# A change to a kernel

A Trainium2 kernel in Tile for eight cores. Each change is traced through the code before it is run; then its result is given, and at the end why.

## The inputs

From the reference program:

~~~python
kernel_name = 'mk_prb_d1_jaxref_r4_c28868'
~~~

The reference program's inputs, by name, type and shape, before any split over the cores:

~~~text
L0_attn_x: bfloat16 [4, 512, 512]
L0_attn_Wq: bfloat16 [512, 512]
L0_attn_bq: bfloat16 [512]
L0_attn_Wk: bfloat16 [512, 512]
L0_attn_bk: bfloat16 [512]
L0_attn_Wv: bfloat16 [512, 512]
L0_attn_bv: bfloat16 [512]
L0_attn_Wo: bfloat16 [512, 512]
L0_attn_bo: bfloat16 [512]
L0_ffn_gate_cp: bfloat16 [8134]
L0_ffn_up_cp: bfloat16 [8134]
L0_ffn_down_cp: bfloat16 [8134]
~~~

## The kernel

This version passes the check below.

~~~python
import numpy as np
import ml_dtypes
import concourse.bass as bass
from concourse import mybir
from concourse.libnrt import ArmIdentity, get_dma_mask_from_physical
BF = mybir.dt.bfloat16
F32 = mybir.dt.float32
I32 = mybir.dt.int32
AF = mybir.ActivationFunctionType
OP = mybir.AluOpType
ET = mybir.EngineType
AX = mybir.AxisListType
NCTRL = 8134
NB, BQ, NTAP = 52, 20, 6
KR = BQ * NTAP
XW = 1033
PADL = 8
SAFE = 60.0
GROUPS = [list(range(8))]
NARM = 128
KOFF = [0, 512, 896, 1152]
def input_shard_spec():
    return {
        "L0_attn_x": (("core_b", "hbm"), None, None),
        "L0_attn_Wq": (None, "core_a"),
        "L0_attn_Wk": (None, "core_a"),
        "L0_attn_Wv": (None, "core_a"),
        "L0_attn_Wo": ("core_a", None),
        "L0_attn_bq": ("core_a",),
        "L0_attn_bk": ("core_a",),
        "L0_attn_bv": ("core_a",),
    }
def _xq(ql):
    return (ql // 140) * 139 + ql % 140
def _spline_tables():
    n = 2048 * 512
    t = np.linspace(0.0, NCTRL - 1.0, n, dtype=np.float64)
    i = np.clip(np.floor(t).astype(np.int64), 0, NCTRL - 2)
    f = (t - i).astype(np.float32).astype(np.float64)
    f2, f3 = f * f, f * f * f
    co = np.stack([0.5 * (-f + 2 * f2 - f3), 0.5 * (2 - 5 * f2 + 3 * f3),
                   0.5 * (f + 4 * f2 - 3 * f3), 0.5 * (-f2 + f3)])
    idx = np.stack([np.clip(i + k, 0, NCTRL - 1) for k in (-1, 0, 1, 2)])
    nt = np.zeros((8, BQ, NTAP, NB, 128), np.float64)
    base = []
    ql = np.arange(1024)
    x = _xq(ql)
    pp = np.arange(128)
    for c in range(8):
        s = (1024 * c + ql)[:, None] * 128 + pp[None, :]
        ix = idx[:, s] - x[None, :, None]
        lo = int(ix.min())
        assert ix.max() - lo < NTAP, (c, lo, ix.max())
        base.append(lo)
        for k in range(4):
            np.add.at(nt, (c, (ql % BQ)[:, None], ix[k] - lo, (ql // BQ)[:, None], pp[None, :]), co[k][s])
    assert min(base) + PADL >= 0
    assert max(base) + NTAP + XW <= NCTRL + 64
    return nt.reshape(8, KR, NB * 128).astype(ml_dtypes.bfloat16), base
def _attn_tables():
    slope = 2.0 ** (-0.5 * (np.arange(16) + 1))
    out = np.zeros((8, 128, 56), np.float32)
    p = np.arange(128)
    for c in range(8):
        half = c // 4
        cf = 1.0 / 16 if half else 1.0
        for j in range(8):
            for kt in range(4):
                out[c, :, j * 4 + kt] = slope[half * 8 + j] * (kt * 128 + p - 511.0)
        for g in range(2):
            out[c, :, 32 + g] = (1.0 / np.sqrt(32.0)) / slope[g * 4 + p // 32]
        for qt in range(4):
            out[c, :, 36 + qt * 4:40 + qt * 4] = cf * (384 - 128 * qt)
        out[c, :, 52] = cf
    return out
def _shift_tables():
    out = np.zeros((8, 128, 512), np.float32)
    q = np.arange(512)
    r = np.arange(128) % 32
    for c in range(8):
        cf = 1.0 / 16 if c // 4 else 1.0
        out[c] = np.where(r[:, None] == 0, -cf * (q[None, :] - 511.0), (q[None, :] % 128) // 4 == r[:, None] - 1)
    return out.astype(ml_dtypes.bfloat16)
def _const_tables():
    out = np.zeros((128, 128 + BQ * 2 + 128 + 256 + 96), np.float32)
    out[:, 0:128] = np.eye(128)
    for r in range(KR):
        out[r, 128 + r // NTAP] = 1.0
        out[r, 128 + BQ + r // NTAP] = 0.5
    out[:, 168:296] = 1.0
    a = np.arange(128)
    r = a % 32
    out[:, 296:424] = np.where(r[:, None] == 0, 1.0, np.where(a[None, :] >= 4 * r[:, None], -30000.0, 0.0))
    out[:, 424:552] = (a[:, None] // 4 == r[None, :] - 1) & (r[None, :] > 0)
    m = np.arange(32) % 4
    own = (a[:, None] // 32 == m[None, :]).astype(np.float32)
    for g in range(2):
        out[:, 552 + 32 * g:584 + 32 * g] = own * 2.0 ** -(g * 4.0 + m + 1)
    out[:, 616:648] = own
    return out.astype(ml_dtypes.bfloat16)
def kernel(tc, ins, outs):
    nc = tc.nc
    x_d = ins["L0_attn_x"]
    wq_d, wk_d, wv_d, wo_d = (ins["L0_attn_W" + s] for s in "qkvo")
    bq_d, bk_d, bv_d, bo_d = (ins["L0_attn_b" + s] for s in "qkvo")
    cps = [ins["L0_ffn_%s_cp" % s] for s in ("gate", "up", "down")]
    out_d = outs[0].rearrange("b s d -> (b s) d")
    nt_np, base = _spline_tables()
    NTD = nc.inline_tensor(nt_np, name="spline_nt")
    ATD = nc.inline_tensor(_attn_tables(), name="attn_tab")
    STD = nc.inline_tensor(_shift_tables(), name="shift_tab")
    CTD = nc.inline_tensor(_const_tables(), name="const_tab")
    for c in range(8):
        assert (c * 65066 + 371) // 64 == base[c] + PADL
    sb = tc.sbuf_pool(name="sb", bufs=1)
    psA = tc.psum_pool(name="psA", bufs=4)
    psF = tc.psum_pool(name="psF", bufs=2)
    psC = tc.psum_pool(name="psC", bufs=2)
    dr = tc.tile_pool(name="dr", bufs=1, space=bass.MemoryType.DRAM)
    wk = tc.sbuf_pool(name="wkp", bufs=3)
    with sb as sb, psA as psA, psF as psF, psC as psC, dr as dr, wk as wkp, tc.manual_schedule():
        def bankA(name):
            return psA.tile([128, 512], F32, name=name, tag="A")
        def bankF(name):
            return psF.tile([128, 512], F32, name=name, tag="F")
        def bankC(name):
            return psC.tile([128, 512], F32, name=name, tag="C")
        cpad = dr.tile([PADL + 3 * NCTRL + 64], BF, name="cpad")
        def cpd(w):
            return dict(out=cpad[PADL + w * NCTRL:PADL + (w + 1) * NCTRL].rearrange("(a b) -> a b", a=14), in_=cps[w][:].rearrange("(a b) -> a b", a=14))
        x_sb = sb.tile([128, 4, 512], BF, name="x_sb")
        xr = x_d[0].rearrange("(t p) f -> p t f", p=128)
        nc.sync.dma_start(out=x_sb[:, 0:2, :], in_=xr[:, 0:2, :])
        nc.scalar.dma_start(out=x_sb[:, 2:4, :], in_=xr[:, 2:4, :])
        nc.sync.dma_start(**cpd(0))
        nc.scalar.dma_start(**cpd(1))
        nc.gpsimd.dma_start(**cpd(2))
        nc.gpsimd.dma_start(out=cpad[0:PADL].unsqueeze(0), in_=cps[0][0:PADL].unsqueeze(0))
        nc.gpsimd.dma_start(out=cpad[PADL + 3 * NCTRL:PADL + 3 * NCTRL + 64].unsqueeze(0), in_=cps[0][0:64].unsqueeze(0))
        ct = sb.tile([128, 648], BF, name="ct")
        nc.sync.dma_start(out=ct[:], in_=CTD[:])
        ident, rmask, rmaskh, ones = ct[:, 0:128], ct[0:KR, 128:148], ct[0:KR, 148:168], ct[:, 168:296]
        augd, mpat = ct[:, 296:424], ct[:, 424:552]
        hsq, hsk = [ct[:, 552:584], ct[:, 584:616]], ct[:, 616:648]
        pid = nc.sync.partition_id()
        wsb = {}
        for nm_, d in (("q", wq_d), ("k", wk_d), ("v", wv_d)):
            wsb[nm_] = sb.tile([128, 4, 256], BF, name="w" + nm_)
            nc.scalar.dma_start(out=wsb[nm_][:], in_=d[:].rearrange("(c p) n -> p c n", p=128))
        at = sb.tile([128, 56], F32, name="at")
        nc.sync.dma_start(out=at[:], in_=ATD[bass.ds(pid, 1), :, :].rearrange("a p f -> (a p) f"))
        bqk = sb.tile([128, 4], BF, name="bqk")
        nc.gpsimd.dma_start(out=bqk[:, 0:2], in_=bq_d[:].rearrange("(g p) -> p g", p=128))
        nc.gpsimd.dma_start(out=bqk[:, 2:4], in_=bk_d[:].rearrange("(g p) -> p g", p=128))
        cpb = sb.tile([KR, 3, XW], BF, name="cpb")
        off = nc.sync.snap((pid * 65066 + 371) // 64)
        for w in range(3):
            srcw = cpad[bass.ds(off + w * NCTRL, XW)]
            srcw = bass.AP(tensor=srcw.tensor, offset=srcw.offset, ap=[[0, BQ], [1, NTAP], [1, XW]])
            nc.sync.dma_start(out=cpb[:, w, :], in_=srcw)
        nt = sb.tile([KR, NB, 128], BF, name="nt")
        for a, b in ((0, 26), (26, 52)):
            nc.sync.dma_start(out=nt[:, a:b, :].rearrange("p a b -> p (a b)"),
                              in_=NTD[bass.ds(pid, 1), :, a * 128:b * 128].rearrange("a p f -> (a p) f"))
        bvb = sb.tile([128, 256], BF, name="bvb")
        nc.gpsimd.dma_start(out=bvb[:], in_=bv_d[:].unsqueeze(0).to_broadcast([128, 256]))
        nm = sb.tile([128, 2, 512], BF, name="nm")
        nc.sync.dma_start(out=nm[:], in_=STD[bass.ds(pid, 1), :, :].rearrange("a p f -> p a f").to_broadcast([128, 2, 512]))
        bob = sb.tile([128, 512], BF, name="bob")
        nc.sync.dma_start(out=bob[:], in_=bo_d[:].unsqueeze(0).to_broadcast([128, 512]))
        wo = sb.tile([128, 2, 512], BF, name="wo")
        nc.sync.dma_start(out=wo[:], in_=wo_d[:].rearrange("(g p) n -> p g n", p=128))
        pidv = nc.vector.partition_id()
        halfv = pidv // 4
        gu = [sb.tile([128, 4, 1024], BF, name="gu%d" % i) for i in range(2)]
        dw = sb.tile([128, 8, 512], BF, name="dw")
        rb = [sb.tile([128, 512], BF, name="rb%d" % i) for i in range(2)]
        ob = [sb.tile([128, 8, 512], BF, name="ob%d" % i) for i in range(2)]
        nc.vector.memset(ob[0][:].bitcast(F32), 0.0)
        nc.gpsimd.memset(ob[1][:].bitcast(F32), 0.0)
        wt = sb.tile([128, 512], F32, name="wt")
        nc.gpsimd.iota(wt[:], pattern=[[1, 512]], base=-511, channel_multiplier=0, allow_small_or_imprecise_dtypes=True)
        nc.gpsimd.affine_select(wt[:, 384:512], wt[:, 384:512], pattern=[[-1, 128]], compare_op=OP.is_ge, fill=-3e7, base=0, channel_multiplier=1)
        mh = sb.tile([128, 4], F32, name="mh")
        nc.gpsimd.memset(mh[:], -0.5)
        cc_cm = tc.collective(replica_groups=GROUPS, shared_outs=[gu[0][:], gu[1][:], dw[:], rb[0][:], rb[1][:], ob[0][:], ob[1][:]], sems=7)
        cc = cc_cm.__enter__()
        arms = {a.logical: a for a in (ArmIdentity(k, n=NARM) for k in range(NARM))}
        def mask(a, b):
            return get_dma_mask_from_physical(a.pa.phys, b.pa.phys)
        def bits(m):
            return bin(m).count("1")
        def send(arm, peer, dst, src, sem):
            cc.remote_dma(dst, src, remote_sem=sem, pid=peer.pa.pnc, routing_id=peer.pa.rid, dma_engine_mask=mask(arm, peer))
        st = sb.tile([128, 4, 6], F32, name="st")
        mv = sb.tile([128, 4, 2], F32, name="mv")
        ve = sb.tile([128, 4], F32, name="ve")
        rs = sb.tile([128, 4], F32, name="rs")
        xn = sb.tile([128, 4, 512], BF, name="xn")
        xnT = sb.tile([128, 4, 512], BF, name="xnT")
        for t2 in range(2):
            s = slice(2 * t2, 2 * t2 + 2)
            for t in range(2 * t2, 2 * t2 + 2):
                nc.vector.bn_stats(st[:, t, :], x_sb[:, t, :])
            for t in range(2 * t2, 2 * t2 + 2):
                nc.vector.bn_aggr(mv[:, t, :], st[:, t, :])
            nc.vector.tensor_scalar_add(ve[:, s], mv[:, s, 1], 1e-5)
            nc.gpsimd.tensor_tensor(rs[:, s], ve[:, s], mh[:, s], op=OP.pow)
            for t in range(2 * t2, 2 * t2 + 2):
                nc.vector.tensor_scalar(xn[:, t, :], x_sb[:, t, :], mv[:, t, 0:1], rs[:, t:t + 1], op0=OP.subtract, op1=OP.mult)
                tp = psF.tile([128, 4, 128], BF, name="tp", tag="F")
                for c in range(4):
                    nc.tensor.transpose(tp[:, c, :], xn[:, t, c * 128:(c + 1) * 128], ident)
                nc.scalar.copy(xnT[:, :, t * 128:(t + 1) * 128], tp[:])
        nc.gpsimd.tensor_scalar(wt[:], wt[:], at[:, 52:53], None, op0=OP.mult)
        bqf = sb.tile([128, 4], F32, name="bqf")
        nc.vector.tensor_copy(bqf[:], bqk[:])
        qT = sb.tile([128, 2, 512], BF, name="qT")
        kT = sb.tile([128, 2, 512], BF, name="kT")
        v = sb.tile([128, 4, 256], BF, name="v")
        R = sb.tile([KR, NB, 3, BQ], BF, name="R")
        wgu = sb.tile([128, 2, 2, 4, 128], BF, name="wgu")
        wd8 = sb.tile([128, 2, 4, 512], BF, name="wd8")
        M = sb.tile([128, 2, 4, 4], F32, name="M")
        Mt = sb.tile([128, 2, 4, 4, 32], BF, name="Mt")
        P = [sb.tile([128, 4, 1280], BF, name="P%d" % g) for g in range(2)]
        ctx = sb.tile([128, 2, 512], BF, name="ctx")
        def qk(g):
            pq = bankC("pq")
            for c in range(4):
                nc.tensor.matmul(pq[:], lhsT=wsb["q"][:, c, g * 128:(g + 1) * 128], rhs=xnT[:, c, :], start=c == 0, stop=c == 3)
            nc.vector.tensor_scalar(qT[:, g, :], pq[:], bqf[:, g:g + 1], at[:, 32 + g:33 + g], op0=OP.add, op1=OP.mult)
            pk = bankC("pk")
            for c in range(4):
                nc.tensor.matmul(pk[:], lhsT=wsb["k"][:, c, g * 128:(g + 1) * 128], rhs=xnT[:, c, :], start=c == 0, stop=c == 3)
            nc.scalar.activation(kT[:, g, :], pk[:], AF.Identity, bias=bqf[:, 2 + g:3 + g])
        def vv(t2):
            pv = psF.tile([128, 2, 256], F32, name="pv", tag="F")
            for tt in range(2):
                t = t2 * 2 + tt
                for c in range(4):
                    nc.tensor.matmul(pv[:, tt, :], lhsT=xnT[:, c, t * 128:(t + 1) * 128], rhs=wsb["v"][:, c, :], start=c == 0, stop=c == 3)
            nc.vector.tensor_tensor(v[:, t2 * 2:t2 * 2 + 2, :], pv[:], bvb[:].unsqueeze(1).to_broadcast([128, 2, 256]), op=OP.add)
        def masks(w):
            m = rmaskh if w == 2 else rmask
            i0 = cpb[:, w, 0:973].rearrange("p (g x) -> p g x", g=7)
            i0 = bass.AP(tensor=i0.tensor, offset=i0.offset, ap=[list(i0.ap[0]), [139, 7], [20, 7], [1, 20]])
            nc.vector.tensor_tensor(R[:, 0:49, w, :].rearrange("p (g b) q -> p g b q", g=7), i0,
                                    m.unsqueeze(1).unsqueeze(1).to_broadcast([KR, 7, 7, BQ]), op=OP.mult)
            nc.vector.tensor_tensor(R[:, 49:52, w, :], cpb[:, w, 973:1033].rearrange("p (b q) -> p b q", b=3),
                                    m.unsqueeze(1).to_broadcast([KR, 3, BQ]), op=OP.mult)
        def spline(bk):
            ps = (psF if bk % 2 else psC).tile([128, 3, 160], F32, name="ps", tag="F" if bk % 2 else "C")
            nq = 160 if bk < 6 else 64
            for b8 in range(8):
                b = bk * 8 + b8
                if b >= NB:
                    break
                m = min(BQ, nq - b8 * BQ)
                nc.tensor.matmul(ps[:, :, b8 * BQ:b8 * BQ + m], lhsT=nt[:, b, :], rhs=R[:, b, :, 0:m], start=True, stop=True)
            o0, no = bk * 40, nq // 4
            lo = o0
            while lo < o0 + no:
                hi = min(o0 + no, (lo // 128 + 1) * 128)
                nc.scalar.copy(wgu[:, lo // 128, :, :, lo % 128:lo % 128 + hi - lo],
                               ps[:, 0:2, (lo - o0) * 4:(hi - o0) * 4].rearrange("p w (o c) -> p w c o", c=4))
                lo = hi
            nh = nq // 16
            for h in range(2):
                nc.vector.tensor_copy(wd8[:, h, 0, :].rearrange("p (i o) -> p i o", i=8)[:, :, bk * 10:bk * 10 + nh],
                                      ps[:, 2, 0:nq].rearrange("p (o h i) -> p h i o", h=2, i=8)[:, h])
        def smax(g, qt):
            kw = (qt + 1) * 128
            s2 = [bankA("s2") for _ in range(4)]
            for h in range(4):
                r = slice(32 * h, 32 * h + 32)
                nc.tensor.matmul(s2[h][:, 0:kw], lhsT=qT[r, g, qt * 128:qt * 128 + 128], rhs=kT[r, g, 0:kw], start=True, stop=True)
            for h in range(4):
                junk = wkp.tile([128, 512], BF, name="junk")
                nc.vector.tensor_tensor_reduce(out=junk[:, 0:kw], in0=s2[h][:, 0:kw], in1=wt[:, 512 - kw:512], scale=1.0, scalar=-1e30,
                                               op0=OP.add, op1=OP.max, accum_out=M[:, g, qt, h:h + 1])
        def nmx(g):
            nc.vector.tensor_tensor(Mt[:, g, :, :, 0], at[:, 36:52].rearrange("p (a b) -> p a b", a=4), M[:, g], op=OP.subtract)
            tp = psA.tile([128, 4, 128], BF, name="tpm", tag="A")
            for qt in range(4):
                nc.tensor.transpose(tp[:, qt, :], Mt[:, g, qt].rearrange("p a b -> p (a b)"), ident)
            nc.vector.tensor_copy(nm[:, g, :], tp[:].rearrange("p a b -> p (a b)"))
        def sexp(g, kt):
            n = 512 - kt * 128
            s1 = [bankA("s1") for _ in range(4)]
            for h in range(4):
                r = slice(32 * h, 32 * h + 32)
                nc.tensor.matmul(s1[h][:, 0:n], lhsT=kT[r, g, kt * 128:kt * 128 + 128], rhs=qT[r, g, kt * 128:512], start=True, stop=False)
            for h in range(4):
                r = slice(32 * h, 32 * h + 32)
                nc.tensor.matmul(s1[h][:, 0:128], lhsT=augd[r, :], rhs=nm[r, g, kt * 128:kt * 128 + 128], start=False, stop=kt == 3)
            if kt < 3:
                for h in range(4):
                    r = slice(32 * h, 32 * h + 1)
                    nc.tensor.matmul(s1[h][:, 128:n], lhsT=ones[r, :], rhs=nm[r, g, kt * 128 + 128:512], start=False, stop=True, tile_position=(32 * h, 0))
            for h in range(4):
                j = g * 4 + h
                nc.scalar.activation(P[g][:, h, KOFF[kt]:KOFF[kt] + n], s1[h][:, 0:n], AF.Exp,
                                     bias=at[:, j * 4 + kt:j * 4 + kt + 1], scale=float(2.0 ** (-0.5 * (j + 1))))
            dg = P[g][:, :, KOFF[kt]:KOFF[kt] + 128]
            nc.gpsimd.affine_select(dg, dg, pattern=[[0, 4], [1, 128]], compare_op=OP.is_ge, fill=0.0, base=0, channel_multiplier=-1)
        pcl = {}
        def av(g, kt):
            n = 512 - kt * 128
            if kt == 0:
                pcl[g] = (bankC("pc"), bankC("pl"))
            pc, pl = pcl[g]
            for h in range(4):
                r = slice(32 * h, 32 * h + 32)
                nc.tensor.matmul(pc[r, kt * 128:512], lhsT=v[:, kt, (g * 4 + h) * 32:(g * 4 + h) * 32 + 32], rhs=P[g][:, h, KOFF[kt]:KOFF[kt] + n],
                                 start=kt == 0, stop=kt == 3)
            for h in range(4):
                r = slice(32 * h, 32 * h + 32)
                nc.tensor.matmul(pl[r, kt * 128:512], lhsT=ones[:, 0:32], rhs=P[g][:, h, KOFF[kt]:KOFF[kt] + n], start=kt == 0, stop=kt == 3)
        def ctxo(g):
            pc, pl = pcl[g]
            rl = wkp.tile([128, 512], F32, name="rl")
            nc.vector.reciprocal(rl[:], pl[:])
            nc.vector.tensor_tensor(ctx[:, g, 0:256], pc[:, bass.ds(256 - halfv * 256, 256)], rl[:, bass.ds(256 - halfv * 256, 256)], op=OP.mult)
            nc.vector.tensor_tensor(ctx[:, g, 256:512], pc[:, bass.ds(halfv * 256, 256)], rl[:, bass.ds(halfv * 256, 256)], op=OP.mult)
        def norms():
            sq = sb.tile([128, 2, 2, 512], BF, name="sq")
            nc.vector.tensor_tensor(sq[:, 0], qT[:], qT[:], op=OP.mult)
            nc.vector.tensor_tensor(sq[:, 1], kT[:], kT[:], op=OP.mult)
            pn = bankF("pn")
            for i in range(4):
                w, g = i // 2, i % 2
                nc.tensor.matmul(pn[32 * i:32 * i + 32, :], lhsT=hsk if w else hsq[g], rhs=sq[:, w, g, :], start=True, stop=True)
            mx = sb.tile([128, 1], BF, name="mx")
            nc.vector.reduce_max(mx[:], pn[:], axis=AX.X)
            return mx
        def flag(mx):
            pt = bankF("pt")
            nc.tensor.matmul(pt[0:1, 0:128], lhsT=mx[:], rhs=ident, start=True, stop=True)
            row = sb.tile([1, 128], F32, name="row")
            nc.vector.tensor_copy(row[:], pt[0:1, 0:128])
            bnd = sb.tile([1, 1], F32, name="bnd")
            jk = sb.tile([1, 64], F32, name="jk")
            nc.vector.tensor_tensor_reduce(out=jk[:], in0=row[:, 0:64], in1=row[:, 64:128], scale=1.0, scalar=0.0, op0=OP.mult, op1=OP.max, accum_out=bnd[:])
            fl = sb.tile([1, 1], I32, name="fl")
            nc.vector.tensor_scalar(fl[:], bnd[:], SAFE * SAFE, None, op0=OP.is_gt)
            return fl
        def true_max(fl):
            unsafe = nc.values_load(fl[0:1, 0:1], engines=(ET.PE, ET.DVE), min_val=0, max_val=1)
            with tc.If(unsafe == 1, preferred_fallthrough_block=False):
                nc.vector.tensor_copy(Mt[:].rearrange("p a b c d -> p (a b) (c d)"), mpat.unsqueeze(1).to_broadcast([128, 8, 128]))
                for g in range(2):
                    for qt in range(4):
                        smax(g, qt)
                    nmx(g)
        def sendgu(oh):
            for arm in tc.SwitchCoreId([ET.Pool], n=NARM):
                r = arm.logical % 8
                tot = 0
                for i in range(4):
                    peer = arms[arm.logical ^ i]
                    send(arm, peer, gu[oh][:, r % 4, :], wgu[:, oh].rearrange("p a b c -> p (a b c)"), cc.sems[oh])
                    tot += bits(mask(peer, arm))
                cc.wait_inc(cc.sems[oh], tot, acquire=[gu[oh][:]])
        it_sb = sb.tile([128, 8, 512], BF, name="it_sb")
        xo = sb.tile([128, 4, 512], BF, name="xo")
        xb = sb.tile([128, 2, 512], F32, name="xb")
        its = {}
        def ffn_g(it):
            oh, b = it // 4, it % 4
            pg = bankF("pg")
            for c in range(4):
                nc.tensor.matmul(pg[:], lhsT=gu[oh][:, b, c * 128:(c + 1) * 128], rhs=xo[:, c, :], start=c == 0, stop=c == 3)
            th = wkp.tile([128, 512], F32, name="th")
            nc.scalar.activation(th[:], pg[:], AF.Tanh, scale=0.5)
            sg = wkp.tile([128, 512], BF, name="sg")
            nc.vector.scalar_tensor_tensor(sg[:], th[:], 1.0, pg[:], op0=OP.add, op1=OP.mult)
            its[it] = sg
        def ffn_u(it):
            oh, b = it // 4, it % 4
            pu = bankF("pu")
            for c in range(4):
                nc.tensor.matmul(pu[:], lhsT=gu[oh][:, b, (4 + c) * 128:(5 + c) * 128], rhs=xo[:, c, :], start=c == 0, stop=c == 3)
            ub = wkp.tile([128, 512], BF, name="ub")
            nc.scalar.copy(ub[:], pu[:])
            nc.gpsimd.tensor_tensor(it_sb[:, it, :], its[it][:], ub[:], op=OP.mult)
        for w in range(3):
            masks(w)
        qk(0)
        qk(1)
        for bk in range(4):
            spline(bk)
        sendgu(0)
        mx = norms()
        for bk in range(4, 7):
            spline(bk)
        sendgu(1)
        fl = flag(mx)
        for h in range(2):
            nc.vector.tensor_copy(wd8[:, h, 1:4, :], wd8[:, h, 0, :].unsqueeze(1).to_broadcast([128, 3, 512]))
        inc = cc.remote_dma_broadcast_einops(dw[:], wd8[:].rearrange("p a b f -> p (a b) f"), remote_sem=cc.sems[2], rearrange="R p S f -> S p R f")
        cc.wait_inc(cc.sems[2], inc, acquire=[dw[:]])
        nc.vector.tensor_copy(xo[:, :, 0:256], xnT[:, :, bass.ds(256 - halfv * 256, 256)])
        nc.vector.tensor_copy(xo[:, :, 256:512], xnT[:, :, bass.ds(halfv * 256, 256)])
        vv(0)
        vv(1)
        true_max(fl)
        for i in range(8):
            sexp(i // 4, i % 4)
            ffn_g(i)
            if i:
                av((i - 1) // 4, (i - 1) % 4)
            if i == 4:
                ctxo(0)
            ffn_u(i)
        av(1, 3)
        ctxo(1)
        nc.vector.tensor_tensor(xb[:], x_sb[:, bass.ds(halfv * 2, 2), :], bob[:].unsqueeze(1).to_broadcast([128, 2, 512]), op=OP.add)
        part = sb.tile([128, 2, 512], BF, name="part")
        mine = [sb.tile([128, 512], BF, name="mine%d" % i) for i in range(2)]
        acc = [bankA("acc") for _ in range(4)]
        def down(tt):
            for k in range(8):
                oh, b = k // 4, k % 4
                ic = 2 * b + oh
                nc.tensor.matmul(acc[tt][:], lhsT=it_sb[:, k, tt * 128:(tt + 1) * 128], rhs=dw[:, :, ic * 64:(ic + 1) * 64], start=k == 0, stop=False)
        def oproj(tt):
            for g in range(2):
                nc.tensor.matmul(acc[tt][:], lhsT=ctx[:, g, tt * 128:(tt + 1) * 128], rhs=wo[:, g, :], start=False, stop=g == 1)
        def finish(tt):
            if tt < 2:
                nc.scalar.copy(part[:, tt, :], acc[tt][:])
                for arm in tc.SwitchCoreId([ET.Pool], n=NARM):
                    peer = arms[arm.logical ^ 4]
                    send(arm, peer, rb[tt][:], part[:, tt, :], cc.sems[3 + tt])
                    cc.wait_inc(cc.sems[3 + tt], bits(mask(peer, arm)), acquire=[rb[tt][:]])
            else:
                t = tt - 2
                nc.vector.tensor_tensor(xb[:, t, :], xb[:, t, :], rb[t][:], op=OP.add)
                nc.vector.tensor_tensor(mine[t][:], acc[tt][:], xb[:, t, :], op=OP.add)
                for arm in tc.SwitchCoreId([ET.Pool], n=NARM):
                    r = arm.logical % 8
                    root = arms[arm.logical - r]
                    send(arm, root, ob[t][:, (r % 4) * 2 + r // 4, :], mine[t][:], cc.sems[5 + t])
                    if r == 0:
                        cc.wait_inc(cc.sems[5 + t], sum(bits(mask(arms[arm.logical + k], root)) for k in range(8)), acquire=[ob[t][:]])
                nc.sync.dma_start(out=out_d.rearrange("(r t p) f -> p r t f", r=8, t=2)[:, :, t, :], in_=ob[t][:])
        down(0)
        down(1)
        oproj(0)
        finish(0)
        oproj(1)
        finish(1)
        for tt in (2, 3):
            down(tt)
            oproj(tt)
            finish(tt)
        cc_cm.__exit__(None, None, None)
~~~

## The check

Each version is built for the chip and then run in the instruction-level simulator with its race detector on. The run must end, and the outputs must be finite and agree with the reference within bounds. A version can fail by a data race, a semaphore race, a deadlock, NaN or inf, wrong values, a read of memory that it has not written, or a refusal by the build. The simulator fills memory that was never written with NaN and refuses most reads of bytes that still belong to an earlier tile. Tile gives a tile its slot at its first write; tiles of one tag take their slots in the order in which the code first writes them, while other ready work may be reordered; a deadlock over slots is found when the kernel is built.

## Change 1, to the kernel above

~~~diff
--- before.py
+++ after.py
@@ -128,6 +128,8 @@
         cpad = dr.tile([PADL + 3 * NCTRL + 64], BF, name="cpad")
         def cpd(w):
             return dict(out=cpad[PADL + w * NCTRL:PADL + (w + 1) * NCTRL].rearrange("(a b) -> a b", a=14), in_=cps[w][:].rearrange("(a b) -> a b", a=14))
+        warm = sb.tile([128, 512], BF, name="warm")
+        nc.vector.memset(warm[:], 0.0)
         x_sb = sb.tile([128, 4, 512], BF, name="x_sb")
         xr = x_d[0].rearrange("(t p) f -> p t f", p=128)
         nc.sync.dma_start(out=x_sb[:, 0:2, :], in_=xr[:, 0:2, :])
@@ -146,9 +148,8 @@
         wsb = {}
         for nm_, d in (("q", wq_d), ("k", wk_d), ("v", wv_d)):
             wsb[nm_] = sb.tile([128, 4, 256], BF, name="w" + nm_)
+        for nm_, d in (("q", wq_d), ("k", wk_d)):
             nc.scalar.dma_start(out=wsb[nm_][:], in_=d[:].rearrange("(c p) n -> p c n", p=128))
-        at = sb.tile([128, 56], F32, name="at")
-        nc.sync.dma_start(out=at[:], in_=ATD[bass.ds(pid, 1), :, :].rearrange("a p f -> (a p) f"))
         bqk = sb.tile([128, 4], BF, name="bqk")
         nc.gpsimd.dma_start(out=bqk[:, 0:2], in_=bq_d[:].rearrange("(g p) -> p g", p=128))
         nc.gpsimd.dma_start(out=bqk[:, 2:4], in_=bk_d[:].rearrange("(g p) -> p g", p=128))
@@ -159,32 +160,35 @@
             srcw = bass.AP(tensor=srcw.tensor, offset=srcw.offset, ap=[[0, BQ], [1, NTAP], [1, XW]])
             nc.sync.dma_start(out=cpb[:, w, :], in_=srcw)
         nt = sb.tile([KR, NB, 128], BF, name="nt")
-        for a, b in ((0, 26), (26, 52)):
+        def ntload(a, b):
             nc.sync.dma_start(out=nt[:, a:b, :].rearrange("p a b -> p (a b)"),
                               in_=NTD[bass.ds(pid, 1), :, a * 128:b * 128].rearrange("a p f -> (a p) f"))
+        ntload(0, 32)
+        at = sb.tile([128, 56], F32, name="at")
+        nc.sync.dma_start(out=at[:], in_=ATD[bass.ds(pid, 1), :, :].rearrange("a p f -> (a p) f"))
+        ntload(32, 52)
+        nc.sync.dma_start(out=wsb["v"][:], in_=wv_d[:].rearrange("(c p) n -> p c n", p=128))
+        nm = sb.tile([128, 2, 512], BF, name="nm")
+        nc.sync.dma_start(out=nm[:], in_=STD[bass.ds(pid, 1), :, :].rearrange("a p f -> p a f").to_broadcast([128, 2, 512]))
         bvb = sb.tile([128, 256], BF, name="bvb")
         nc.gpsimd.dma_start(out=bvb[:], in_=bv_d[:].unsqueeze(0).to_broadcast([128, 256]))
-        nm = sb.tile([128, 2, 512], BF, name="nm")
-        nc.sync.dma_start(out=nm[:], in_=STD[bass.ds(pid, 1), :, :].rearrange("a p f -> p a f").to_broadcast([128, 2, 512]))
         bob = sb.tile([128, 512], BF, name="bob")
         nc.sync.dma_start(out=bob[:], in_=bo_d[:].unsqueeze(0).to_broadcast([128, 512]))
         wo = sb.tile([128, 2, 512], BF, name="wo")
         nc.sync.dma_start(out=wo[:], in_=wo_d[:].rearrange("(g p) n -> p g n", p=128))
         pidv = nc.vector.partition_id()
         halfv = pidv // 4
+        def warmup(n):
+            wp = bankA("wp")
+            for _ in range(n):
+                nc.tensor.matmul(wp[:], lhsT=warm[:, 0:128], rhs=warm[:], start=True, stop=True)
         gu = [sb.tile([128, 4, 1024], BF, name="gu%d" % i) for i in range(2)]
         dw = sb.tile([128, 8, 512], BF, name="dw")
         rb = [sb.tile([128, 512], BF, name="rb%d" % i) for i in range(2)]
-        ob = [sb.tile([128, 8, 512], BF, name="ob%d" % i) for i in range(2)]
-        nc.vector.memset(ob[0][:].bitcast(F32), 0.0)
-        nc.gpsimd.memset(ob[1][:].bitcast(F32), 0.0)
-        wt = sb.tile([128, 512], F32, name="wt")
-        nc.gpsimd.iota(wt[:], pattern=[[1, 512]], base=-511, channel_multiplier=0, allow_small_or_imprecise_dtypes=True)
-        nc.gpsimd.affine_select(wt[:, 384:512], wt[:, 384:512], pattern=[[-1, 128]], compare_op=OP.is_ge, fill=-3e7, base=0, channel_multiplier=1)
+        ob = [sb.tile([128, 8, n], BF, name="ob%d" % i) for i, n in enumerate((512, 256, 256))]
         mh = sb.tile([128, 4], F32, name="mh")
         nc.gpsimd.memset(mh[:], -0.5)
-        cc_cm = tc.collective(replica_groups=GROUPS, shared_outs=[gu[0][:], gu[1][:], dw[:], rb[0][:], rb[1][:], ob[0][:], ob[1][:]], sems=7)
-        cc = cc_cm.__enter__()
+        warmup(13)
         arms = {a.logical: a for a in (ArmIdentity(k, n=NARM) for k in range(NARM))}
         def mask(a, b):
             return get_dma_mask_from_physical(a.pa.phys, b.pa.phys)
@@ -198,20 +202,27 @@
         rs = sb.tile([128, 4], F32, name="rs")
         xn = sb.tile([128, 4, 512], BF, name="xn")
         xnT = sb.tile([128, 4, 512], BF, name="xnT")
+        sl = [slice(0, 2), slice(2, 4)]
         for t2 in range(2):
-            s = slice(2 * t2, 2 * t2 + 2)
             for t in range(2 * t2, 2 * t2 + 2):
                 nc.vector.bn_stats(st[:, t, :], x_sb[:, t, :])
             for t in range(2 * t2, 2 * t2 + 2):
                 nc.vector.bn_aggr(mv[:, t, :], st[:, t, :])
-            nc.vector.tensor_scalar_add(ve[:, s], mv[:, s, 1], 1e-5)
-            nc.gpsimd.tensor_tensor(rs[:, s], ve[:, s], mh[:, s], op=OP.pow)
-            for t in range(2 * t2, 2 * t2 + 2):
-                nc.vector.tensor_scalar(xn[:, t, :], x_sb[:, t, :], mv[:, t, 0:1], rs[:, t:t + 1], op0=OP.subtract, op1=OP.mult)
-                tp = psF.tile([128, 4, 128], BF, name="tp", tag="F")
-                for c in range(4):
-                    nc.tensor.transpose(tp[:, c, :], xn[:, t, c * 128:(c + 1) * 128], ident)
-                nc.scalar.copy(xnT[:, :, t * 128:(t + 1) * 128], tp[:])
+            nc.vector.tensor_scalar_add(ve[:, sl[t2]], mv[:, sl[t2], 1], 1e-5)
+            nc.gpsimd.tensor_tensor(rs[:, sl[t2]], ve[:, sl[t2]], mh[:, sl[t2]], op=OP.pow)
+        for t in range(4):
+            nc.vector.tensor_scalar(xn[:, t, :], x_sb[:, t, :], mv[:, t, 0:1], rs[:, t:t + 1], op0=OP.subtract, op1=OP.mult)
+            tp = psF.tile([128, 4, 128], BF, name="tp", tag="F")
+            for c in range(4):
+                nc.tensor.transpose(tp[:, c, :], xn[:, t, c * 128:(c + 1) * 128], ident)
+            nc.scalar.copy(xnT[:, :, t * 128:(t + 1) * 128], tp[:])
+        for o in ob:
+            nc.gpsimd.memset(o[:].bitcast(F32), 0.0)
+        cc_cm = tc.collective(replica_groups=GROUPS, shared_outs=[gu[0][:], gu[1][:], dw[:], rb[0][:], rb[1][:]] + [o[:] for o in ob], sems=8)
+        cc = cc_cm.__enter__()
+        wt = sb.tile([128, 512], F32, name="wt")
+        nc.gpsimd.iota(wt[:], pattern=[[1, 512]], base=-511, channel_multiplier=0, allow_small_or_imprecise_dtypes=True)
+        nc.gpsimd.affine_select(wt[:, 384:512], wt[:, 384:512], pattern=[[-1, 128]], compare_op=OP.is_ge, fill=-3e7, base=0, channel_multiplier=1)
         nc.gpsimd.tensor_scalar(wt[:], wt[:], at[:, 52:53], None, op0=OP.mult)
         bqf = sb.tile([128, 4], F32, name="bqf")
         nc.vector.tensor_copy(bqf[:], bqk[:])
@@ -224,18 +235,18 @@
         M = sb.tile([128, 2, 4, 4], F32, name="M")
         Mt = sb.tile([128, 2, 4, 4, 32], BF, name="Mt")
         P = [sb.tile([128, 4, 1280], BF, name="P%d" % g) for g in range(2)]
-        ctx = sb.tile([128, 2, 512], BF, name="ctx")
+        ctx = sb.tile([128, 2, 2, 2, 128], BF, name="ctx")
         def qk(g):
-            pq = bankC("pq")
+            pq = (bankF if g else bankC)("pq")
             for c in range(4):
                 nc.tensor.matmul(pq[:], lhsT=wsb["q"][:, c, g * 128:(g + 1) * 128], rhs=xnT[:, c, :], start=c == 0, stop=c == 3)
             nc.vector.tensor_scalar(qT[:, g, :], pq[:], bqf[:, g:g + 1], at[:, 32 + g:33 + g], op0=OP.add, op1=OP.mult)
-            pk = bankC("pk")
+            pk = (bankF if g else bankC)("pk")
             for c in range(4):
                 nc.tensor.matmul(pk[:], lhsT=wsb["k"][:, c, g * 128:(g + 1) * 128], rhs=xnT[:, c, :], start=c == 0, stop=c == 3)
             nc.scalar.activation(kT[:, g, :], pk[:], AF.Identity, bias=bqf[:, 2 + g:3 + g])
         def vv(t2):
-            pv = psF.tile([128, 2, 256], F32, name="pv", tag="F")
+            pv = psC.tile([128, 2, 256], F32, name="pv", tag="C")
             for tt in range(2):
                 t = t2 * 2 + tt
                 for c in range(4):
@@ -250,7 +261,7 @@
             nc.vector.tensor_tensor(R[:, 49:52, w, :], cpb[:, w, 973:1033].rearrange("p (b q) -> p b q", b=3),
                                     m.unsqueeze(1).to_broadcast([KR, 3, BQ]), op=OP.mult)
         def spline(bk):
-            ps = (psF if bk % 2 else psC).tile([128, 3, 160], F32, name="ps", tag="F" if bk % 2 else "C")
+            ps = psA.tile([128, 3, 160], F32, name="ps", tag="A")
             nq = 160 if bk < 6 else 64
             for b8 in range(8):
                 b = bk * 8 + b8
@@ -317,12 +328,24 @@
             for h in range(4):
                 r = slice(32 * h, 32 * h + 32)
                 nc.tensor.matmul(pl[r, kt * 128:512], lhsT=ones[:, 0:32], rhs=P[g][:, h, KOFF[kt]:KOFF[kt] + n], start=kt == 0, stop=kt == 3)
-        def ctxo(g):
+        later = []
+        def drain(n):
+            for _ in range(min(n, len(later))):
+                later.pop(0)()
+        def ctxev(g):
             pc, pl = pcl[g]
-            rl = wkp.tile([128, 512], F32, name="rl")
-            nc.vector.reciprocal(rl[:], pl[:])
-            nc.vector.tensor_tensor(ctx[:, g, 0:256], pc[:, bass.ds(256 - halfv * 256, 256)], rl[:, bass.ds(256 - halfv * 256, 256)], op=OP.mult)
-            nc.vector.tensor_tensor(ctx[:, g, 256:512], pc[:, bass.ds(halfv * 256, 256)], rl[:, bass.ds(halfv * 256, 256)], op=OP.mult)
+            num = sb.tile([128, 512], F32, name="num%d" % g)
+            den = sb.tile([128, 512], F32, name="den%d" % g)
+            nc.scalar.copy(den[:], pl[:])
+            nc.scalar.copy(num[:], pc[:])
+            pcl[g] = (num, den)
+        def ctxo(g, t):
+            pc, pl = pcl[g]
+            c = slice(t * 128, (t + 1) * 128)
+            rl = wkp.tile([128, 128], F32, name="rl")
+            nc.vector.reciprocal(rl[:], pl[:, c])
+            po = 1 - halfv if t < 2 else halfv
+            nc.vector.tensor_tensor(ctx[:, g, t % 2, bass.ds(po, 1), :].rearrange("p a b -> p (a b)"), pc[:, c], rl[:], op=OP.mult)
         def norms():
             sq = sb.tile([128, 2, 2, 512], BF, name="sq")
             nc.vector.tensor_tensor(sq[:, 0], qT[:], qT[:], op=OP.mult)
@@ -362,28 +385,58 @@
                     send(arm, peer, gu[oh][:, r % 4, :], wgu[:, oh].rearrange("p a b c -> p (a b c)"), cc.sems[oh])
                     tot += bits(mask(peer, arm))
                 cc.wait_inc(cc.sems[oh], tot, acquire=[gu[oh][:]])
-        it_sb = sb.tile([128, 8, 512], BF, name="it_sb")
-        xo = sb.tile([128, 4, 512], BF, name="xo")
+        it_sb = sb.tile([128, 2, 8, 256], BF, name="it_sb")
+        xo = sb.tile([128, 4, 2, 2, 128], BF, name="xo")
         xb = sb.tile([128, 2, 512], F32, name="xb")
         its = {}
-        def ffn_g(it):
-            oh, b = it // 4, it % 4
-            pg = bankF("pg")
-            for c in range(4):
-                nc.tensor.matmul(pg[:], lhsT=gu[oh][:, b, c * 128:(c + 1) * 128], rhs=xo[:, c, :], start=c == 0, stop=c == 3)
-            th = wkp.tile([128, 512], F32, name="th")
-            nc.scalar.activation(th[:], pg[:], AF.Tanh, scale=0.5)
-            sg = wkp.tile([128, 512], BF, name="sg")
-            nc.vector.scalar_tensor_tensor(sg[:], th[:], 1.0, pg[:], op0=OP.add, op1=OP.mult)
-            its[it] = sg
-        def ffn_u(it):
-            oh, b = it // 4, it % 4
-            pu = bankF("pu")
-            for c in range(4):
-                nc.tensor.matmul(pu[:], lhsT=gu[oh][:, b, (4 + c) * 128:(5 + c) * 128], rhs=xo[:, c, :], start=c == 0, stop=c == 3)
-            ub = wkp.tile([128, 512], BF, name="ub")
-            nc.scalar.copy(ub[:], pu[:])
-            nc.gpsimd.tensor_tensor(it_sb[:, it, :], its[it][:], ub[:], op=OP.mult)
+        def ffn(i, w):
+            st_, pr = i // 4, i % 4
+            pt = psF.tile([128, 2, 256], F32, name="pgu", tag="F")
+            for j in range(2):
+                k = pr * 2 + j
+                for c in range(4):
+                    nc.tensor.matmul(pt[:, j, :], lhsT=gu[k // 4][:, k % 4, (w * 4 + c) * 128:(w * 4 + c + 1) * 128],
+                                     rhs=xo[:, c, st_].rearrange("p a b -> p (a b)"), start=c == 0, stop=c == 3)
+            if w == 0:
+                th = wkp.tile([128, 2, 256], F32, name="th")
+                nc.scalar.activation(th[:], pt[:], AF.Tanh, scale=0.5)
+                sg = wkp.tile([128, 2, 256], BF, name="sg")
+                nc.vector.scalar_tensor_tensor(sg[:], th[:], 1.0, pt[:], op0=OP.add, op1=OP.mult)
+                its[i] = sg
+            else:
+                ub = wkp.tile([128, 2, 256], BF, name="ub")
+                nc.scalar.copy(ub[:], pt[:])
+                nc.gpsimd.tensor_tensor(it_sb[:, st_, pr * 2:pr * 2 + 2, :], its[i][:], ub[:], op=OP.mult)
+        part = sb.tile([128, 2, 512], BF, name="part")
+        mine = [sb.tile([128, 512], BF, name="mine%d" % i) for i in range(2)]
+        accs = {}
+        def down(st_, po, lo=0, hi=512):
+            key = (st_, po, lo)
+            acc = accs[key] = bankA("acc")
+            ts = slice(po * 128, po * 128 + 128)
+            for k in range(8):
+                ic = 2 * (k % 4) + k // 4
+                nc.tensor.matmul(acc[:, 0:hi - lo], lhsT=it_sb[:, st_, k, ts], rhs=dw[:, lo // 64:hi // 64, ic * 64:(ic + 1) * 64], start=k == 0, stop=False)
+            for g in range(2):
+                nc.tensor.matmul(acc[:, 0:hi - lo], lhsT=ctx[:, g, st_, po, :], rhs=wo[:, g, lo:hi], start=False, stop=g == 1)
+        def sendpart(st_):
+            nc.scalar.copy(part[:, st_, :], accs[st_, 0, 0][:])
+            for arm in tc.SwitchCoreId([ET.Pool], n=NARM):
+                peer = arms[arm.logical ^ 4]
+                send(arm, peer, rb[st_][:], part[:, st_, :], cc.sems[3 + st_])
+                cc.wait_inc(cc.sems[3 + st_], bits(mask(peer, arm)), acquire=[rb[st_][:]])
+        def addpart(st_):
+            nc.vector.tensor_tensor(xb[:, st_, :], xb[:, st_, :], rb[st_][:], op=OP.add)
+        def sendout(n, st_, lo, hi):
+            nc.vector.tensor_tensor(mine[st_][:, lo:hi], accs[st_, 1, lo][:, 0:hi - lo], xb[:, st_, lo:hi], op=OP.add)
+            for arm in tc.SwitchCoreId([ET.Pool], n=NARM):
+                r = arm.logical % 8
+                root = arms[arm.logical - r]
+                send(arm, root, ob[n][:, (r % 4) * 2 + r // 4, :], mine[st_][:, lo:hi], cc.sems[5 + n])
+                if r == 0:
+                    cc.wait_inc(cc.sems[5 + n], sum(bits(mask(arms[arm.logical + k], root)) for k in range(8)), acquire=[ob[n][:]])
+            nc.sync.dma_start(out=out_d.rearrange("(r t p) f -> p r t f", r=8, t=2)[:, :, st_, lo:hi], in_=ob[n][:])
+        warmup(3)
         for w in range(3):
             masks(w)
         qk(0)
@@ -394,65 +447,58 @@
         mx = norms()
         for bk in range(4, 7):
             spline(bk)
-        sendgu(1)
         fl = flag(mx)
-        for h in range(2):
-            nc.vector.tensor_copy(wd8[:, h, 1:4, :], wd8[:, h, 0, :].unsqueeze(1).to_broadcast([128, 3, 512]))
-        inc = cc.remote_dma_broadcast_einops(dw[:], wd8[:].rearrange("p a b f -> p (a b) f"), remote_sem=cc.sems[2], rearrange="R p S f -> S p R f")
-        cc.wait_inc(cc.sems[2], inc, acquire=[dw[:]])
-        nc.vector.tensor_copy(xo[:, :, 0:256], xnT[:, :, bass.ds(256 - halfv * 256, 256)])
-        nc.vector.tensor_copy(xo[:, :, 256:512], xnT[:, :, bass.ds(halfv * 256, 256)])
+        for i, src in ((0, 1 - halfv), (1, halfv)):
+            nc.vector.tensor_copy(xo[:, :, :, i, :], xnT[:, :, bass.ds(src * 256, 256)].rearrange("p c (s t) -> p c s t", s=2))
         vv(0)
         vv(1)
+        sendgu(1)
         true_max(fl)
-        for i in range(8):
-            sexp(i // 4, i % 4)
-            ffn_g(i)
+        def dwork(h):
+            nc.vector.tensor_copy(wd8[:, h, 1:4, :], wd8[:, h, 0, :].unsqueeze(1).to_broadcast([128, 3, 512]))
+        later.extend([lambda: dwork(0), lambda: dwork(1)])
+        steps = [(g, kt) for g in range(2) for kt in range(4)]
+        for i in range(4):
+            sexp(*steps[2 * i])
+            ffn(i, 0)
+            drain(1)
             if i:
-                av((i - 1) // 4, (i - 1) % 4)
-            if i == 4:
-                ctxo(0)
-            ffn_u(i)
+                av(*steps[2 * i - 1])
+            if i == 2:
+                ctxev(0)
+                later.extend([lambda t=t: ctxo(0, t) for t in range(4)])
+            sexp(*steps[2 * i + 1])
+            drain(1)
+            ffn(i, 1)
+            av(*steps[2 * i])
+            if i == 1:
+                inc = cc.remote_dma_broadcast_einops(dw[:], wd8[:].rearrange("p a b f -> p (a b) f"), remote_sem=cc.sems[2], rearrange="R p S f -> S p R f")
+                cc.wait_inc(cc.sems[2], inc, acquire=[dw[:]])
+        ffn(4, 0)
         av(1, 3)
-        ctxo(1)
+        ctxev(1)
+        later.extend([lambda t=t: ctxo(1, t) for t in (0, 2, 1, 3)])
+        drain(2)
+        ffn(4, 1)
+        drain(2)
+        ffn(5, 0)
         nc.vector.tensor_tensor(xb[:], x_sb[:, bass.ds(halfv * 2, 2), :], bob[:].unsqueeze(1).to_broadcast([128, 2, 512]), op=OP.add)
-        part = sb.tile([128, 2, 512], BF, name="part")
-        mine = [sb.tile([128, 512], BF, name="mine%d" % i) for i in range(2)]
-        acc = [bankA("acc") for _ in range(4)]
-        def down(tt):
-            for k in range(8):
-                oh, b = k // 4, k % 4
-                ic = 2 * b + oh
-                nc.tensor.matmul(acc[tt][:], lhsT=it_sb[:, k, tt * 128:(tt + 1) * 128], rhs=dw[:, :, ic * 64:(ic + 1) * 64], start=k == 0, stop=False)
-        def oproj(tt):
-            for g in range(2):
-                nc.tensor.matmul(acc[tt][:], lhsT=ctx[:, g, tt * 128:(tt + 1) * 128], rhs=wo[:, g, :], start=False, stop=g == 1)
-        def finish(tt):
-            if tt < 2:
-                nc.scalar.copy(part[:, tt, :], acc[tt][:])
-                for arm in tc.SwitchCoreId([ET.Pool], n=NARM):
-                    peer = arms[arm.logical ^ 4]
-                    send(arm, peer, rb[tt][:], part[:, tt, :], cc.sems[3 + tt])
-                    cc.wait_inc(cc.sems[3 + tt], bits(mask(peer, arm)), acquire=[rb[tt][:]])
-            else:
-                t = tt - 2
-                nc.vector.tensor_tensor(xb[:, t, :], xb[:, t, :], rb[t][:], op=OP.add)
-                nc.vector.tensor_tensor(mine[t][:], acc[tt][:], xb[:, t, :], op=OP.add)
-                for arm in tc.SwitchCoreId([ET.Pool], n=NARM):
-                    r = arm.logical % 8
-                    root = arms[arm.logical - r]
-                    send(arm, root, ob[t][:, (r % 4) * 2 + r // 4, :], mine[t][:], cc.sems[5 + t])
-                    if r == 0:
-                        cc.wait_inc(cc.sems[5 + t], sum(bits(mask(arms[arm.logical + k], root)) for k in range(8)), acquire=[ob[t][:]])
-                nc.sync.dma_start(out=out_d.rearrange("(r t p) f -> p r t f", r=8, t=2)[:, :, t, :], in_=ob[t][:])
-        down(0)
-        down(1)
-        oproj(0)
-        finish(0)
-        oproj(1)
-        finish(1)
-        for tt in (2, 3):
-            down(tt)
-            oproj(tt)
-            finish(tt)
+        ffn(5, 1)
+        drain(9)
+        down(0, 0)
+        sendpart(0)
+        ffn(6, 0)
+        down(0, 1)
+        ffn(6, 1)
+        addpart(0)
+        sendout(0, 0, 0, 512)
+        ffn(7, 0)
+        ffn(7, 1)
+        down(1, 0)
+        sendpart(1)
+        down(1, 1, 0, 256)
+        addpart(1)
+        sendout(1, 1, 0, 256)
+        down(1, 1, 256, 512)
+        sendout(2, 1, 256, 512)
         cc_cm.__exit__(None, None, None)
~~~

### Trace

1. The diff, hunk by hunk.
 - `warm` is a new [128, 512] BF tile, zeroed by VectorE.
 - The load of `wsb["v"]` moves from the scalar queue to the sync queue. The `at` load moves between `ntload(0, 32)` and `ntload(32, 52)`. `nm` moves up.
 - `warmup(n)` writes one tag-A bank `wp`. `ob` becomes three tiles, 512, 256 and 256 wide, zeroed by GpSimd just before the collective, which now opens after the layer norm with `sems=8`. `wt` is built after it.
 - The layer norm computes both statistics halves first, then four transposes through tag F.
 - `qk(1)` moves to tag F, `vv` to tag C and `spline` to tag A.
 - `ctx`, `xo` and `it_sb` get new shapes. `ctxev` copies `pl` and `pc` into `den` and `num`; `ctxo(g, t)` works on 128 columns through the list `later`.
 - `ffn(i, w)` handles pairs of blocks per 256 tokens. `down` takes (half, owner, column range). `finish` becomes `sendpart`, `addpart` and `sendout`.
 - The driver loop is rewritten; `sendgu(1)` and the `dw` broadcast move.

2. Who writes the early tiles? `warm` is memset before `warmup(13)`. `wsb["v"]` is allocated in the first loop, loaded by `nc.sync.dma_start(out=wsb["v"][:]...)`, and first read in `vv(0)`. `at` is first read by the `wt` scaling, later in the code than its DMA. `wt` is made by iota, then select, then `tensor_scalar`, all after the collective opens and before `smax`. `mh` is still memset before the `pow`. Every name has its writer.

3. Layer norm: `rs[:, sl[0]]` and `rs[:, sl[1]]` are both computed before the loop over t. Loop t=0 reads `rs[:, 0:1]`, t=3 reads `rs[:, 3:4]`. The four `tp` tiles rotate through two F slots, each freed by its `nc.scalar.copy`. The values are unchanged.

4. The collective: is anything sent before it opens? `send` uses `cc` when called, and the first call is `sendgu(0)`. All three `ob` memsets precede `cc_cm.__enter__()`. Semaphores: 0 and 1 for gu, 2 for dw, 3 and 4 for rb, 5, 6 and 7 for `ob[0..2]`: eight, matching `sems=8`. Each is used in one exchange, so no two phases share a count. For `cc.sems[5 + n]` the root counts the masks of all eight senders, including itself, and each core sends once per n.

5. PSUM: 4 + 2 + 2 banks is unchanged. Does tag A cycle? Its order is `wp`, `wp`, seven `ps`, any `s2` and `tpm`, then four `s1` per `sexp`, then five `acc`. `wp` has no reader and ends with its last matmul. Each `ps` ends with ACT and VectorE copies coded right after it. `s1` ends with its Exp. The fifth `acc`, key (1,1,256), needs the slot of key (0,0,0), already read by `sendpart(0)`. No request waits on a reader coded later.

6. Tags F and C: F takes `tp` ×4, `pq` and `pk` of g=1, `pn`, `pt`, then `pgu`. C takes `pq` and `pk` of g=0, two `pv`, then `pc` and `pl` for each g. When does the second `pc` appear? In the loop, i=0 runs `av(0,0)`; i=1 runs `av(0,1)` and `av(0,2)`; i=2 runs `av(0,3)`, `ctxev(0)`, then `av(1,0)`; i=3 runs `av(1,1)` and `av(1,2)`; `av(1,3)` follows. `ctxev(0)` releases both C banks before `av(1,0)` asks for them, and its ACT copies depend only on matmuls already issued. No deadlock follows.

7. Does `true_max` break because tag A now has earlier users? Its `s2` must wait for ACT readers of `ps`. The block already depended on other engines' work (`wt` from GpSimd, `nm` from a DMA). How the builder merges waits over an untaken branch is not printed. No printed line shows a lost wait, so some uncertainty stays.

8. `later` by hand: i=0 pops `dwork(0)`, then `dwork(1)`. At i=1 it is empty, and the broadcast of `wd8` is issued after both, so blocks 1 to 3 are filled. At i=2 the first drain is empty, `later.extend` after `ctxev(0)` adds four, and the second pops `ctxo(0,0)`. i=3 pops `ctxo(0,1)` and `ctxo(0,2)`. After `ctxev(1)`, `drain(2)` pops (0,3) and (1,0); `drain(2)` pops (1,2) and (1,1); `drain(9)` pops (1,3). All eight precede `down(0, 0)`. `pcl[g]` is looked up at the call and holds SBUF tiles by then.

9. Owner index: for `halfv`=0, tokens t=0,1 get `po`=1 and t=2,3 get 0; for `halfv`=1 the reverse. So `po`=1 is the core's own half and `po`=0 its peer's. `xo` agrees: i=0 copies from `1 - halfv`, i=1 from `halfv`. Ranges: `src * 256` is 0 or 256 in 512 columns, and `ds(po, 1)` is 0 or 1 in a dimension of 2. `sendpart` ships key (st, 0, 0) to `logical ^ 4`; `addpart` adds it to `xb[:, st_]`, the own rows. Correct.

10. `ffn`: `pgu` is [128, 2, 256] F32, 2048 bytes, one bank. j=1 begins with `start=True` in the bank of a finished j=0. The Trainium skill's PSUM page says the first matmul clears bits of the whole bank, not data; j=0 is finished, so its sums remain. i=0 fills blocks 0,1 of `it_sb[:, 0]`; i=3 blocks 6,7; i=4..7 fill `it_sb[:, 1]`. `its[i]` is written at w=0 and read at w=1, with at most one pending against three slots.

11. `down(1, 1, 256, 512)`: rhs is `dw[:, 4:8, ic*64:(ic+1)*64]`, 256 columns, the output columns 256..511 since each slot carries 64. `wo[:, g, 256:512]` matches. The chain starts at k=0 and stops at g=1. `ic` equals the old `2 * b + oh`.

12. Is there an overwrite while a transfer reads? `mine[1][:, 0:256]` is sent, then VectorE writes `[256:512]`; disjoint. `part` has one slice per half. Output DMAs cover disjoint slices of `out_d`. `xb` is formed before `addpart(0)`, on the same engine as its users.

13. A cross-core hang? Every core sends before it waits in `sendgu`, the `dw` broadcast and `sendpart`. The root waits in `sendout(0)`, where others need only its `sendpart(0)`, already sent. GpSimd's `it_sb` products for half 0 are coded before `down(0, 0)`, those of half 1 before `down(1, 0)`. No cycle.

14. Operands: GpSimd's `its[i] * ub` reads SBUF only; the new ACT copies read PSUM into SBUF, legal by the skill's PSUM table. `ctxo` has two SBUF inputs starting at partition 0, the same quadrant. Space: `warm` adds 1024 bytes and `num`/`den` 8192, `rl` gives back 4608, `ob` stays at 16384. A sum of all tiles is near 191 KB against about 213 KB, so it fits.

15. Weighing: no step leaves a fault. The riskiest new access is the dynamic write `ctx[:, g, t % 2, bass.ds(po, 1), :]`; it closes on `drain(9)` standing before `down(0, 0)` and on the owner mapping of step 9. The residue is the slot waits around the `If`. The forecast is a pass.

Verdict before the run: it passes the check (chance of passing: 80 in 100).

### Result

The version passed the check.

## Why change 1 passed

A near version deadlocked:

~~~text
concourse.bass_interp.DeadlockException: Deadlock detected!
Tile pc_2088 (needed by I-2090, InstMatmult from kernel.py::326) is waiting for a slot of tag 'C' of pool 'psC' (bufs=2); all of that tag's slots are held by pc_1919, pl_1920.
If the tiles on a line above must be live at the same time, raise bufs= for their tag or give some of them another tag.
Core 0, ins I-2091, InstMatmult from kernel.py::326 deadlocked waiting for instruction I-2090, InstMatmult from kernel.py::326 to start in instruction I-2091
Core 0, ins I-2092, InstMatmult from kernel.py::326 deadlocked waiting for instruction I-2091, InstMatmult from kernel.py::326 to start in instruction I-2092
[cut]
~~~

From that version to this one:

~~~diff
--- before.py
+++ after.py
@@ -333,4 +333,11 @@
             for _ in range(min(n, len(later))):
                 later.pop(0)()
+        def ctxev(g):
+            pc, pl = pcl[g]
+            num = sb.tile([128, 512], F32, name="num%d" % g)
+            den = sb.tile([128, 512], F32, name="den%d" % g)
+            nc.scalar.copy(den[:], pl[:])
+            nc.scalar.copy(num[:], pc[:])
+            pcl[g] = (num, den)
         def ctxo(g, t):
             pc, pl = pcl[g]
@@ -459,4 +466,5 @@
                 av(*steps[2 * i - 1])
             if i == 2:
+                ctxev(0)
                 later.extend([lambda t=t: ctxo(0, t) for t in range(4)])
             sexp(*steps[2 * i + 1])
@@ -469,4 +477,5 @@
         ffn(4, 0)
         av(1, 3)
+        ctxev(1)
         later.extend([lambda t=t: ctxo(1, t) for t in (0, 2, 1, 3)])
         drain(2)
@@ -476,4 +485,5 @@
         nc.vector.tensor_tensor(xb[:], x_sb[:, bass.ds(halfv * 2, 2), :], bob[:].unsqueeze(1).to_broadcast([128, 2, 512]), op=OP.add)
         ffn(5, 1)
+        drain(9)
         down(0, 0)
         sendpart(0)
~~~

The change splits the attention output into small `ctxo(g, t)` pieces held in `later`, and that is where it could most easily have broken. Tag C has two banks, and `pc` and `pl` of g=0 fill both. In the driver, `av(1,0)` is the second `av` of i=2 and asks for a new pair, but by then at most one of the four `ctxo(0, t)` has been popped. The other three are coded after that request.

`ctxev(0)`, placed just before `later.extend` at i=2, keeps it right. It copies `pl` to `den` and `pc` to `num`, and `pcl[g] = (num, den)` turns every later `ctxo` into an SBUF read. The two ACT copies are then the last readers of the banks, and they come before `av(1,0)`.

The near version lacks `ctxev` and its calls. Its message says a `pc` tile "is waiting for a slot of tag 'C'", with both slots held by `pc_1919, pl_1920`; these are the g=0 pair, since `av` makes one `pc` and one `pl` per g, and the queued `ctxo(0, t)` have still to read them. The deciding rule, from the message and the stated slot rule, is that a tile keeps its slot until its last reader, and code order fixes who asks next; under `tc.manual_schedule()` each engine also keeps its written order, so readers coded behind work that waits for that request cannot run first. The near version also lacks `drain(9)`, without which `ctxo(1, 3)` stays queued; no run shows that alone.

On a chip. No chip run of this version is shown, and a pass in the simulator leaves that open.

The trace in hindsight. The forecast was right. Step 6 decided it, with the slot count the near version's message confirms; step 8 closed the order of the `ctxo` pieces.

Step 13 rests on a false picture: "Every core sends before it waits" and "The root waits in `sendout(0)`". `cc.wait_inc` here executes nothing; later accesses to the acquired buffers wait, so the root's DMA out of `ob[0]` waits, not Pool. The absence of a cycle stands.

Step 5's "Each `ps` ends with ACT and VectorE copies coded right after it" holds, as does its reuse of key (0,0,0).

Step 7 rested on unseen builder behaviour; the result settles that doubt for this version only on the path that ran. Step 14's space total was not itemised; the build accepting it settles the fit.

To carry over. When PSUM evacuation is deferred through a list of callbacks under `tc.manual_schedule()`, count the pops made before the next request for the same tag: if the tag has no free slot left, code every reader of the old tiles before that request, or first copy the tiles to SBUF, or raise `bufs=` or give some of them another tag.
